# A change to a kernel

A Trainium2 kernel in raw Bass. Each change is traced through the code before it is run; then its result is given, and at the end why.

## The inputs

The reference program's inputs, by name, type and shape:

~~~text
x: float32 [2, 1024, 512]
ctx_1024: float32 [2, 2048, 512]
g_xattn: float32 [1]
g_ffn: float32 [1]
L0_xattn_cos: float32 [2048, 32]
L0_xattn_sin: float32 [2048, 32]
L0_xattn_ln_lat_g: float32 [512]
L0_xattn_ln_lat_b: float32 [512]
L0_xattn_ln_ctx_g: float32 [512]
L0_xattn_ln_ctx_b: float32 [512]
L0_xattn_Wq: float32 [512, 1024]
L0_xattn_Wkv: float32 [512, 2048]
L0_xattn_Wo: float32 [1024, 512]
L0_xattn_bo: float32 [512]
L0_ffn_rhs: float32 [512, 512]
~~~

## The kernel

This version passes the check below. Parts that the changes do not touch are left out, as marked.

~~~python
from contextlib import ExitStack
import concourse.bass as bass
from concourse import mybir
F32 = mybir.dt.float32
F32R = mybir.dt.float32r
BF16 = mybir.dt.bfloat16
ALU = mybir.AluOpType
ACT = mybir.ActivationFunctionType
AX = mybir.AxisListType
P = 128
BATCH = 2
NQ = 1024
NS = 2048
DIM = 512
HEADS = 16
DHEAD = 64
HALF = DHEAD // 2
INNER = HEADS * DHEAD
KT = DIM // P
CH = 512
CT = CH // P
QCH = BATCH * NQ // CH
CCH = BATCH * NS // CH
QUADS = HEADS // 4
PAIRS = HEADS // 2
ALLPAIRS = BATCH * PAIRS
STEPS = NS // P
OT = INNER // P
EPS = 1e-5
SCALE = DHEAD**-0.5
# ... lines 31 to 34 left out
def flamingo_kernel(
    nc: bass.Bass,
    x: bass.AP,
    context: bass.AP,
    g_xattn: bass.AP,
    g_ffn: bass.AP,
    cos_t: bass.AP,
    sin_t: bass.AP,
    affines: bass.AP,
    wq: bass.AP,
    wkv: bass.AP,
    wo: bass.AP,
    bo: bass.AP,
    rhs_t: bass.AP,
    out: bass.AP,
):
    q_scr = nc.dram_tensor("q_scr", (BATCH, INNER, 2, NQ), F32, kind="Internal").ap()
    k_scr = nc.dram_tensor("k_scr", (BATCH, QUADS, 4, P, NS), F32, kind="Internal").ap()
    v_scr = nc.dram_tensor("v_scr", (BATCH * NS, INNER), F32, kind="Internal").ap()
    sum_scr = nc.dram_tensor("sum_scr", (ALLPAIRS, 2, NQ), F32, kind="Internal").ap()
    rec_scr = nc.dram_tensor("rec_scr", (ALLPAIRS, 2, NQ), F32, kind="Internal").ap()
    o_scr = nc.dram_tensor("o_scr", (BATCH, INNER, NQ), F32, kind="Internal").ap()
    with ExitStack() as ctx:
        sb, _, sem = tools(nc, ctx)
        ident = sb("ident", [P, P])
        ident_bf = sb("ident_bf", [P, P], BF16)
        ones = sb("ones", [P, P])
        eps_col = sb("eps_col", [P, 1])
        gates = sb("gates", [P, 2])
        gate_tanh = sb("gate_tanh", [P, 2])
        with ExitStack() as early:
            esb, _, _ = tools(nc, early)
            w_stage = esb("w_stage", [P, 2, 2048])
# ... lines 68 to 85 stand in the diff
        with ExitStack() as stage:
            projections(nc, stage, x, context, cos_t, sin_t, affines, wq, wkv, q_scr, k_scr, v_scr,
                        ident, ident_bf, ones, eps_col, g_xattn, g_ffn, gates, gate_tanh, w_stage, raw, tok, load_pair,
                        v_stored)
        with ExitStack() as scratch:
            ssb, _, _ = tools(nc, scratch)
            rhs_raw = ssb("rhs_raw", [P, KT, DIM])
# ... lines 93 to 99 stand in the diff
                      rhs_raw, rhs_int, diag, bo_row, o_scr, ident, ident_bf, ones)
# ... lines 101 to 107 stand in the diff
        self.wo_lo = sb("wo_lo", [P, OT, DIM], F32R)
# ... lines 109 to 116 stand in the diff
        self.rec_sq = sb("rec_sq", [P, 2, NQ // P])
        self.o_loaded = [sem(f"o_loaded{i}") for i in range(2)]
        self.o_hi_made = sem("o_hi_made3")
        self.sum_copied = sem("sum_copied")
        self.sum_stored = sem("sum_stored")
        self.sum_in = sem("sum_in")
        self.rec_made = sem("rec_made")
        self.rec_stored = sem("rec_stored")
        self.rec_in = sem("rec_in")
        self.o_copied = sem("o_copied")
        self.o_made = sem("o_made")
        self.o_stored = sem("o_stored")
class PairEnds:
    def __init__(self, late, sum_scr, rec_scr, o_scr):
        self.late, self.sum_scr, self.rec_scr, self.o_scr = late, sum_scr, rec_scr, o_scr
    def store_sums(self, sp, n):
        late = self.late
        sp.wait_ge(late.sum_copied, n + 1)
        sp.dma_start(self.sum_scr[n], late.sum_row[0:P:DHEAD, :]).then_inc(late.sum_stored, 16)
    def load_sums(self, sp, n):
        late = self.late
# ... lines 138 to 141 left out
        late = self.late
# ... lines 143 to 145 left out
    def load_reciprocals(self, sp, n):
        late = self.late
        sp.wait_ge(late.rec_stored, 16 * (n + 1))
        for a in range(2):
            sp.dma_start(late.recip[a * DHEAD:(a + 1) * DHEAD, :],
                         self.rec_scr[n, a:a + 1, :].broadcast_to((DHEAD, NQ))).then_inc(late.rec_in, 16)
# ... lines 152 to 154 left out
    def store_output(self, sp, n, b, pair):
        late = self.late
        sp.wait_ge(late.o_made, 2 * (n + 1))
        sp.dma_start(self.o_scr[b, bass.ds(pair * P, P), :], late.o_out[:, :]).then_inc(late.o_stored, 16)
    def reciprocals(self, dve, n):
        late = self.late
        dve.wait_ge(late.sum_in, 16 * (n + 1))
        if not isinstance(n, int) or n >= 1:
            dve.wait_ge(late.rec_stored, 16 * n)
        dve.reciprocal(late.rec_sq[:, :, :], late.sum_sq[:, :, :]).then_inc(late.rec_made, 1)
    def normalise(self, eng, n, half):
        late = self.late
        cols = slice(half * NQ // 2, (half + 1) * NQ // 2)
        if half == 0:
            eng.wait_ge(late.rec_in, 32 * (n + 1))
            eng.wait_ge(late.o_copied, n + 1)
            if not isinstance(n, int) or n >= 1:
                eng.wait_ge(late.o_stored, 16 * n)
        eng.tensor_tensor(late.o_out[:, cols], late.o_raw[:, cols], late.recip[:, cols], ALU.mult
                          ).then_inc(late.o_made, 1)
def tools(nc, ctx):
    def sb(name, shape, dt=F32):
        return ctx.enter_context(nc.sbuf_tensor(name, shape, dt))
    def ps(name, shape, dt=F32):
        return ctx.enter_context(nc.psum_tensor(name, shape, dt))
    def sem(name):
        return ctx.enter_context(nc.semaphore(name))
    return sb, ps, sem
def split_product(pe, acc, stationary, moving, waits=((), (), ())):
    terms = [(s, m) for a, b in ((0, 0), (1, 0), (0, 1))
             for s, m in zip(stationary[a], moving[b], strict=True)]
    for n, (s, m) in enumerate(terms):
# ... lines 187 to 189 left out
        last = pe.matmul(acc, s, m, start=(n == 0), stop=(n == len(terms) - 1))
    return last
def projections(nc, ctx, x, context, cos_t, sin_t, affines, wq, wkv, q_scr, k_scr, v_scr,
                ident, ident_bf, ones, eps_col, g_xattn, g_ffn, gates, gate_tanh, w_stage, raw, tok, load_pair,
                v_stored):
    sb, ps, sem = tools(nc, ctx)
    WST = 2
    gains = sb("gains", [P, 4, KT])
    moments = sb("moments", [P, CT, 6])
# ... lines 199 to 201 left out
    meanvar = sb("meanvar", [P, CT, 2])
    std = sb("std", [P, CT])
    rstd = sb("rstd", [P, CT])
# ... lines 205 to 215 left out
    v_out = sb("v_out", [P, CT, INNER])
# ... lines 217 to 224 left out
    proj_ps = ps("proj_ps", [P, 4, CH])
    turn_ps = ps("turn_ps", [P, KT, CH])
    consts_set = sem("consts_set")
    ident_set = sem("ident_set")
    gains_in = sem("gains_in")
    gates_in = sem("gates_in")
    raw_in = [sem(f"raw_in{i}") for i in range(2)]
    rope_in = [sem(f"rope_in{i}") for i in range(2)]
    stage_in = [sem(f"stage_in{i}") for i in range(WST)]
# ... lines 234 to 240 stand in the diff
    rstd_made = sem("rstd_made")
    normed = sem("normed")
    front_moments_made = sem("front_moments_made")
    front_meanvar_made = sem("front_meanvar_made")
# ... lines 245 to 254 stand in the diff
    tok_lo_made = sem("tok_lo_made")
    q_summed = sem("q_summed")
    q_hi_made = sem("q_hi_made")
    q_lo_made = sem("q_lo_made")
    q_stored = [sem(f"q_stored{i}") for i in range(QSLOT)]
    v_summed = sem("v_summed")
# ... lines 261 to 266 left out
    k_lo_made = sem("k_lo_made")
    k_stored = [sem(f"k_stored{i}") for i in range(2)]
    MT = INNER // P
    IN_TURN = [(what, j) for j in range(QUADS) for what in "kv"]
    K_AHEAD = IN_TURN[:5] + [("k", 3), ("v", 2), ("v", 3)]
    def banks(what, j, order):
# ... lines 273 to 278 stand in the diff
        if isinstance(n, int) and n < QCH + 2:
            eng.wait_ge(q_summed, MT * (n - 1))
        else:
            eng.wait_ge(k_summed, QUADS * (n - QCH - 1))
    block = ctx.enter_context(nc.Block())
    @block.sync
    def _(sp):
        def load_chunk(n, slot, src):
            if not isinstance(n, int) or n >= 2:
                sp.wait_ge(turned, KT * (n - 1))
            sp.dma_start(raw[:, slot, :, :], src.rearrange("(t p) d -> p t d", p=P)).then_inc(raw_in[slot], 16)
        def load_rope(c, slot, s0):
            if not isinstance(c, int) or c >= 2:
                sp.wait_ge(k_rotated, 2 * QUADS * (c - 1))
            for f, table in enumerate((cos_t, sin_t)):
                for j in range(4):
                    sp.dma_start(rope[j * HALF:(j + 1) * HALF, slot, f, :],
                                 table[:, bass.ds(s0, CH)]).then_inc(rope_in[slot], 16)
        def load_stage(w):
# ... lines 298 to 309 left out
            else:
                row = (w - 2) * P
                for k in range(2):
                    sp.dma_start(w_stage[:, s, k * INNER:(k + 1) * INNER],
                                 wkv[row:row + P, k * INNER:(k + 1) * INNER]).then_inc(stage_in[s], 16)
        def store_q(n, m):
            g = MT * n + m
            s = g % QSLOT
            b, c0 = n * CH // NQ, n * CH % NQ
            for part, made, t in ((0, q_hi_made, q_hi), (1, q_lo_made, q_lo)):
                sp.wait_ge(made, g + 1)
                sp.dma_start(q_scr[b, m * P:(m + 1) * P, part, c0:c0 + CH],
# ... lines 322 to 331 stand in the diff
        load_chunk(1, 1, chunk_rows(1))
        load_stage(2)
        load_stage(3)
        for n in range(QCH):
            for m in range(MT):
                store_q(n, m)
# ... lines 338 to 343 left out
        def store_v(c, t, tok0):
            sp.wait_ge(v_copied, CT * c + t + 1)
            sp.dma_start(v_scr[bass.ds(tok0 + t * P, P), :], v_out[:, t, :]).then_inc(v_stored[t], 16)
        def store_k(c, quad, b, s0, part):
            s = quad % 2
            made, t = ((k_hi_made, k_hi), (k_lo_made, k_lo))[part]
            sp.wait_ge(made, QUADS * c + quad + 1)
            for half in range(2):
                sp.dma_start(k_scr[b, quad, 2 * part + half, :, bass.ds(s0, CH)],
                             t[:, s, half, :].bitcast(F32)).then_inc(k_stored[s], 16)
        def context_chunk(c, slot, ahead, order=IN_TURN):
            b, s0, tok0 = sp.snap(c // 4), sp.snap((c % 4) * CH), sp.snap(c * CH)
            for what, j in order:
# ... lines 357 to 365 left out
                if j == 2 and ahead:
                    load_chunk(c + QCH + 2, slot, context[bass.ds(tok0 + 2 * CH, CH), :])
# ... lines 368 to 375 left out
        for s in range(CT):
# ... lines 377 to 379 left out
        sp.wait_ge(turned, KT * (QCH + CCH))
# ... lines 381 to 388 left out
    def _(pool):
        pool.memset(ident[:, :], 0.0).then_inc(consts_set, 1)
# ... lines 391 to 395 left out
        for m in (ident, ident_bf):
# ... lines 397 to 406 left out
    def _(act):
        def split_weight(w):
            s = w % WST
            act.wait_ge(stage_in[s], 32 * (w // WST + 1))
            dst = wq_hi[:, w, :, :] if w < 2 else wkv_hi[:, w - 2, :]
            act.activation(dst, w_stage[:, s, :], ACT.Copy).then_inc(w_hi_made, 1)
# ... lines 413 to 419 stand in the diff
            which = 0 if isinstance(n, int) and n < QCH else 2
            if not isinstance(n, int) or n >= 1:
                act.wait_ge(tok_lo_made, n)
            for k in range(KT):
                act.wait_ge(turned, KT * n + k + 1)
                act.activation(tok[:, k, :], turn_ps[:, k, :], ACT.Identity, bias=gains[:, which + 1, k:k + 1],
                               scale=gains[:, which, k:k + 1]).then_inc(affine_made, 1)
        act.dma_start(gates[:, 0:1], g_xattn.broadcast_to((P, 1))).then_inc(gates_in, 16)
# ... lines 428 to 435 stand in the diff
        split_weight(1)
        for n in range(QCH):
            for m in range(MT):
                g = MT * n + m
                act.wait_ge(q_summed, g + 1)
                if g >= QSLOT:
                    act.wait_ge(q_stored[g % QSLOT], 32 * (g // QSLOT))
                act.activation(q_hi[:, g % QSLOT, :], proj_ps[:, g % 4, :], ACT.Copy).then_inc(q_hi_made, 1)
                if (n, m) == (0, 0):
                    sqrt(1)
                if m == 6 and n + 2 <= QCH:
                    sqrt(n + 2)
# ... lines 448 to 451 left out
        def context_chunk(c, slot, ahead, order=IN_TURN):
            if ahead:
                sqrt(c + QCH + 1)
            for what, j in order:
                if what == "k":
                    if isinstance(c, int) and c == 0 and j == 0:
# ... lines 458 to 461 left out
                    if not (isinstance(c, int) and c == 0 and j < 2):
# ... lines 463 to 465 left out
                act.wait_ge(v_summed, CT * c + j + 1)
                if not (isinstance(c, int) and c == 0):
# ... lines 468 to 474 left out
                context_chunk(2 * i + 2 - slot, slot, True)
        act.wait_ge(gates_in, 32)
        act.activation(gate_tanh[:, :], gates[:, :], ACT.Tanh)
        act.activation(warm[:, 1:2], eps_col[:, :], ACT.Exp)
        context_chunk(CCH - 1, 1, False, K_AHEAD)
    @block.vector
# ... lines 481 to 505 stand in the diff
            last.then_inc(normed, 1)
        def tok_split(n, slot):
            slot_read(dve, n)
            for half in range(2):
                rows = slice(half * KT // 2, (half + 1) * KT // 2)
                dve.wait_ge(affine_made, KT * n + rows.stop)
                last = dve.tensor_copy(tok_hi[:, slot, rows, :], tok[:, rows, :])
            last.then_inc(tok_hi_made, 1)
            dve.wait_ge(tok_hi_made, n + 1)
            dve.tensor_tensor(tok_lo[:, slot, :, :], tok[:, :, :], tok_hi[:, slot, :, :].bitcast(F32),
                              ALU.subtract).then_inc(tok_lo_made, 1)
        def wq_rest(w):
# ... lines 518 to 527 stand in the diff
        measure(1, 1)
        for n in range(QCH):
            slot = (n + 1) % 2
            for m in range(MT):
                g = MT * n + m
                dve.wait_ge(q_hi_made, g + 1)
                dve.tensor_tensor(q_lo[:, g % QSLOT, :], proj_ps[:, g % 4, :],
                                  q_hi[:, g % QSLOT, :].bitcast(F32), ALU.subtract).then_inc(q_lo_made, 1)
                if (n, m) == (0, 0):
                    normalise(1, 1)
                if m == 5 and n + 2 <= QCH:
                    measure(n + 2, n % 2)
                if m == 6 and n + 2 <= QCH:
                    normalise(n + 2, n % 2)
                if m == (4 if n == 0 else 3):
                    tok_split(n + 1, slot)
        def context_chunk(c, slot, ahead):
# ... lines 545 to 547 left out
            for j in range(QUADS):
# ... lines 549 to 551 left out
                for f, made in ((0, k_cos), (1, k_sin)):
                    last = dve.tensor_tensor(made[:, :, :], k_raw[:, s, :, :],
                                             rope[:, slot, f:f + 1, :].broadcast_to((P, 2, CH)), ALU.mult)
                last.then_inc(k_turning, 1)
                dve.wait_ge(k_turning, g + 1)
                if not (isinstance(c, int) and c == 0 and j < 2):
# ... lines 558 to 561 left out
                if not (isinstance(c, int) and c == 0 and j < 2):
# ... lines 563 to 567 left out
                if j == 0 and ahead:
                    normalise(c + QCH + 1, 1 - slot)
                if j == 1 and ahead:
                    tok_split(c + QCH + 1, 1 - slot)
        context_chunk(0, 0, True)
        with dve.Fori(0, CCH // 2 - 1) as i:
            for slot in (1, 0):
                context_chunk(2 * i + 2 - slot, slot, True)
        context_chunk(CCH - 1, 1, False)
# ... lines 577 to 598 stand in the diff
                g = MT * n + m
                if g >= 4:
                    pe.wait_ge(q_lo_made, g - 3)
                w, c0 = m // (MT // 2), m % (MT // 2) * P
                last = split_product(
                    pe, proj_ps[:, g % 4, :],
# ... lines 605 to 607 left out
                last.then_inc(q_summed, 1)
                if m == (4 if n == 0 else 3):
                    turn(n + 1, 1 - slot)
        pe.wait_ge(w_hi_made, 6)
        pe.wait_ge(wkv_lo_made, 4)
        def context_chunk(c, slot, ahead, order=IN_TURN):
            for what, j in order:
                if what == "k":
                    if order is K_AHEAD and j == 3:
                        pe.wait_ge(affine_made, KT * (QCH + CCH))
                    elif not (isinstance(c, int) and c == 0 and j == 0):
                        pe.wait_ge(k_copied, QUADS * c + j)
                    for half in range(2):
                        if isinstance(c, int) and c == 0 and j == 0:
                            pe.wait_ge(q_lo_made, QCH * MT - 1 + half)
                        cols = (2 * j + half) * P
                        last = split_product(
                            pe, banks(what, j, order)[:, half, :],
                            [[w[:, k, cols:cols + P] for k in range(KT)] for w in (wkv_hi, wkv_lo)],
                            [[t[:, slot, k, :] for k in range(KT)] for t in (tok_hi, tok_lo)],
                            [[(tok_hi_made, c + QCH + 1)], [], [(tok_lo_made, c + QCH + 1)]])
                    last.then_inc(k_summed, 1)
                    continue
                if not (isinstance(c, int) and c == 0 and j == 0) and not (order is K_AHEAD and j == 3):
                    pe.wait_ge(v_copied, CT * c + j)
                for half in range(2):
                    cols = INNER + half * CH
                    last = split_product(
                        pe, banks(what, j, order)[:, half, :],
                        [[t[:, slot, k, j * P:(j + 1) * P] for k in range(KT)] for t in (tok_hi, tok_lo)],
                        [[w[:, k, cols:cols + CH] for k in range(KT)] for w in (wkv_hi, wkv_lo)])
                last.then_inc(v_summed, 1)
                if j == 1 and ahead:
                    turn(c + QCH + 1, 1 - slot)
        context_chunk(0, 0, True)
        with pe.Fori(0, CCH // 2 - 1) as i:
            for slot in (1, 0):
                context_chunk(2 * i + 2 - slot, slot, True)
        context_chunk(CCH - 1, 1, False, K_AHEAD)
def attention(nc, ctx, load_pair, k_st, q_st, v_st, kqv_in, v_stored, late, ends, gate_tanh, wo, bo, rhs_t,
              rhs_raw, rhs_int, diag, bo_row, o_scr, ident, ident_bf, ones):
# ... lines 649 to 655 stand in the diff
    wo_raw = sb("wo_raw", [P, 2, DIM])
# ... lines 657 to 663 stand in the diff
    row_ps = sum_ps[:, 0:DIM]
    scored = sem("scored")
    exped = sem("exped")
    clipped = sem("clipped")
    added = sem("added")
    valued = sem("valued")
    summed = sem("summed")
    bo_in = sem("bo_in")
    wo_in = sem("wo_in")
    wo_hi_made = sem("wo_hi_made")
    wo_lo_made = sem("wo_lo_made")
    rhs_in = sem("rhs_in")
    rhs_step = sem("rhs_step")
    diag_made = sem("diag_made")
    rhs_turned = sem("rhs_turned")
# ... lines 679 to 685 stand in the diff
        return isinstance(n, int) and n < k
    def all_pairs(eng, body):
        body(0, 0)
        body(1, 1)
        with eng.Fori(1, ALLPAIRS // 2 - 1) as i:
            for slot in range(2):
                body(2 * i + slot, slot)
# ... lines 693 to 696 left out
    def _(sp):
        def load(n, slot, b, pair):
            quad, j = sp.snap(pair // 2), sp.snap((pair % 2) * 2)
            if not first(n, 2):
                sp.wait_ge(valued, STEPS * (n - 1))
            load_pair(sp, slot, b, quad, j, pair)
        for s in range(CT):
# ... lines 704 to 724 left out
        for t in range(2):
            sp.dma_start(late.o_in[:, t, :, :],
                         o_scr[0, :, t * P:(t + 1) * P].rearrange("(k p) n -> p k n", p=P)).then_inc(late.o_loaded[t], 16)
        ends.fetch_reciprocals(sp, ALLPAIRS - 2)
        ends.store_output(sp, ALLPAIRS - 2, BATCH - 1, PAIRS - 2)
    @block.tensor
    def _(pe):
# ... lines 732 to 746 stand in the diff
            pe.wait_ge(clipped, g + 1)
            if s == 0 and not first(n):
                pe.wait_ge(late.o_copied, n)
            for half in range(2):
                cols = slice(half * 512, (half + 1) * 512)
                for a in range(2):
                    rows = slice(a * DHEAD, (a + 1) * DHEAD)
                    last = pe.matmul(value_ps[rows, cols], v_st[slot][:, s, rows], prob[:, s % PSLOT, a, cols],
                                     start=(s == 0), stop=(s == STEPS - 1))
            last.then_inc(valued, 1)
        def sums(n, slot):
            pe.wait_ge(added, (STEPS - 1) * (n + 1))
# ... lines 759 to 761 left out
            for half in range(2):
                cols = slice(half * 512, (half + 1) * 512)
                for a in range(2):
                    last = pe.matmul(sum_ps[a * DHEAD:(a + 1) * DHEAD, cols], ones[:, 0:DHEAD],
                                     prob_sum[:, slot, a, cols], start=True, stop=True)
            last.then_inc(summed, 1)
        def pair(n, slot):
            scores(n, slot, 0)
            if not first(n):
                values(n - 1, 1 - slot, STEPS - 1)
            for s in range(1, STEPS):
# ... lines 773 to 776 left out
                if isinstance(n, int) and n == 1 and s == 9:
                    pe.wait_ge(rhs_step, KT + 2 + 3 * KT)
                    pe.wait_ge(late.sum_copied, 1)
                    for k in range(KT):
                        for t in range(KT):
                            last = pe.transpose(rhs_ps[:, k, t, :], rhs_int[:, t, k * P:(k + 1) * P], ident_bf[:, :])
                    last.then_inc(rhs_turned, 1)
                if isinstance(n, int) and n == 1 and s == 12:
                    pe.wait_ge(diag_made, KT)
                    pe.wait_ge(rhs_copied, 1)
                    for t in range(KT):
                        last = pe.matmul(row_ps[:, t * P:(t + 1) * P], ones[:, :], diag[:, t, :], start=True, stop=True)
                    last.then_inc(row_made, 1)
        all_pairs(pe, pair)
        values(ALLPAIRS - 1, 1, STEPS - 1)
        sums(ALLPAIRS - 1, 1)
# ... lines 793 to 806 stand in the diff
                act.wait_ge(late.o_made, 2 * n)
            act.activation(late.o_raw[:, :], value_ps[:, :], ACT.Copy).then_inc(late.o_copied, 1)
        def copy_sums(n):
            act.wait_ge(summed, n + 1)
            if not first(n):
                act.wait_ge(late.sum_stored, 16 * n)
            act.activation(late.sum_row[:, :], sum_ps[:, :], ACT.Copy).then_inc(late.sum_copied, 1)
        def pair(n, slot):
# ... lines 815 to 817 left out
            for s in range(1, STEPS):
# ... lines 819 to 821 left out
                if isinstance(n, int) and n == 0 and s in WO_STEPS:
# ... lines 823 to 825 left out
                if isinstance(n, int) and n == 0 and s == 14:
                    act.wait_ge(rhs_step, KT + 1)
                    for t in range(KT):
                        act.activation(diag[:, t, :], ident[:, :], ACT.Copy, scale=rhs_scale[:, t:t + 1]).then_inc(diag_made, 1)
                if isinstance(n, int) and n == 1 and s == 11:
                    act.wait_ge(rhs_turned, 1)
                    act.activation(late.rhs_qt[:, :, :], rhs_ps, ACT.Copy).then_inc(rhs_copied, 1)
                if isinstance(n, int) and n == 1 and s == 14:
                    act.wait_ge(row_made, 1)
                    act.activation(late.scale_row[:, :], row_ps, ACT.Copy).then_inc(row_copied, 1)
        all_pairs(act, pair)
# ... lines 837 to 841 left out
    def _(dve):
        def quantise_rhs(k):
# ... lines 844 to 855 left out
            if k in range(12, 12 + 3 * KT):
                op, t = divmod(k - 12, KT)
                row = rhs_raw[:, t, :]
                dve.wait_ge(rhs_step, KT + 2 if op == 0 else KT + 3 + (op - 1) * KT + t)
                if op == 0:
                    made = dve.tensor_scalar(row, row, rhs_inv[:, t:t + 1], ROUND, ALU.mult, ALU.add)
                elif op == 1:
                    made = dve.tensor_scalar(row, row, ROUND + INT8_MAX, ROUND - INT8_MAX, ALU.min, ALU.max)
                else:
                    made = dve.tensor_scalar(rhs_int[:, t, :], row, ROUND, None, ALU.subtract)
                made.then_inc(rhs_step, 1)
        def add_probs(n, slot, s):
            dve.wait_ge(clipped, STEPS * n + s + 1)
            total = prob_sum[:, slot, :, :]
            if s == 1:
                if not first(n, 2):
                    dve.wait_ge(summed, n - 1)
                dve.tensor_tensor(total, prob[:, 0, :, :], prob[:, 1, :, :], ALU.add).then_inc(added, 1)
            else:
                dve.wait_ge(added, (STEPS - 1) * n + s - 1)
                dve.tensor_tensor(total, total, prob[:, s % PSLOT, :, :], ALU.add).then_inc(added, 1)
        def pair(n, slot):
            for s in range(STEPS):
                tile = prob[:, s % PSLOT, :, :]
                dve.wait_ge(exped, 2 * (STEPS * n + s) + 2)
                dve.tensor_scalar(tile, tile, CLIP_LOW, CLIP_HIGH, ALU.max, ALU.min).then_inc(clipped, 1)
                behind = 0 if isinstance(n, int) and n == ALLPAIRS - 1 else 1
                if s == 0 and not first(n):
                    add_probs(n - 1, 1 - slot, STEPS - 1)
# ... lines 885 to 888 left out
                if s in (10, 13) and not first(n):
                    ends.normalise(dve, n - 1, s // 13)
                if first(n, 2):
                    quantise_rhs(STEPS * n + s)
        all_pairs(dve, pair)
    @block.gpsimd
    def _(pool):
        pool.wait_ge(bo_in, 16)
        pool.tensor_scalar(late.bo_gated[:, :], bo_row[:, :], gate_tanh[:, 0:1], None, ALU.mult)
        for w in range(WO_PIECES):
            rows = slice(2 * w, 2 * w + 2)
            pool.wait_ge(wo_hi_made, w + 1)
            pool.tensor_tensor(late.wo_lo[:, rows, :], wo_raw[:, :, :], late.wo_hi[:, rows, :].bitcast(F32),
                               ALU.subtract).then_inc(wo_lo_made, 1)
def output(nc, ctx, x, o_scr, out, late, ends, gate_tanh, ident_bf, eps_col):
    sb, ps, sem = tools(nc, ctx)
    TILES = BATCH * NQ // P
    TPB = NQ // P
# ... lines 907 to 931 left out
    wo_ps = ps("wo_ps", [P, 2, DIM])
    turn_ps = ps("turn3_ps", [P, 2, 2 * KT, P], BF16)
    ffn_ps = ps("ffn_ps", [P, 2, DIM])
# ... lines 935 to 941 left out
    meanvar_made = sem("meanvar_made3")
    std_made = sem("std_made3")
# ... lines 944 to 950 left out
    def first(t, k=1):
        return isinstance(t, int) and t < k
    def is_last(t):
        return isinstance(t, int) and t == TILES - 1
    def there(t):
        return not isinstance(t, int) or 0 <= t < TILES
    def all_turns(eng, turn):
        for t in range(PEELED):
            turn(t, [(t - k) % 2 for k in range(DEPTH + 1)])
        with eng.Fori(PEELED // 2, TILES // 2) as i:
            for j in range(2):
                turn(2 * i + j, [(j - k) % 2 for k in range(DEPTH + 1)])
        for t in range(TILES, TILES + DEPTH):
            turn(t, [(t - k) % 2 for k in range(DEPTH + 1)])
    def mid_slot(eng, t):
        return t % 4 if isinstance(t, int) else eng.snap(t % 4)
    block = ctx.enter_context(nc.Block())
    @block.sync
    def _(sp):
        def load_x(t, s, row):
            if not first(t, 2):
                sp.wait_ge(biased, t - 1)
            sp.dma_start(x_in[:, s, :], x[bass.ds(row, P), :]).then_inc(x_loaded[s], 16)
        def turn(t, slots):
            b, col, row = sp.snap(t // TPB), sp.snap((t % TPB) * P), sp.snap((t - 1) * P)
            s = slots[0]
            if there(t) and not first(t, 2):
                sp.wait_ge(o_lo_made, t - 1)
                sp.dma_start(late.o_in[:, s, :, :],
                             o_scr[b, :, bass.ds(col, P)].rearrange("(k p) n -> p k n", p=P)
                             ).then_inc(late.o_loaded[s], 16)
            if there(t - 1):
                load_x(t - 1, slots[1], row)
            if isinstance(t, int) and t in (1, 2, 4, 5):
                {1: ends.store_sums, 2: ends.load_sums, 4: ends.store_reciprocals,
                 5: ends.load_reciprocals}[t](sp, LAST)
            if isinstance(t, int) and t == TPB - 1:
                ends.store_output(sp, LAST, BATCH - 1, PAIRS - 1)
                sp.wait_ge(late.o_stored, 16 * ALLPAIRS)
        all_turns(sp, turn)
# ... lines 991 to 993 left out
    def _(pe):
        def turn(t, slots):
            terms = []
            if there(t - 1):
                s = slots[1]
                pe.wait_ge(late.o_hi_made, t)
                if not first(t - 1, 2):
                    pe.wait_ge(mid_made, t - 2)
                terms = [(o[:, s, k, :], w[:, k, :]) for o, w in
                         ((late.o_hi, late.wo_hi), (late.o_hi, late.wo_lo), (o_lo, late.wo_hi)) for k in range(OT)]
            def attend(part):
                for n in part:
                    last = pe.matmul(wo_ps[:, slots[1], :], *terms[n], start=(n == 0), stop=(n == 3 * OT - 1))
                return last
            if terms:
                attend(range(0, 2 * OT))
            if there(t - 3):
                s = slots[3]
                pe.wait_ge(int_made, t - 2)
                if not first(t - 3, 2):
                    pe.wait_ge(qt_copied, t - 4)
                for k in range(KT):
                    last = pe.transpose(turn_ps[:, s, k, :], y_int[:, s, k * P:(k + 1) * P], ident_bf[:, :])
                last.then_inc(int_turned, 1)
            if terms:
                pe.wait_ge(o_lo_made, t)
                attend(range(2 * OT, 3 * OT)).then_inc(attended, 1)
            if there(t - 3):
                pe.wait_ge(qt_copied, t - 2)
                if not first(t - 3, 2):
                    pe.wait_ge(z_made, t - 4)
                for k in range(KT):
                    last = pe.matmul(ffn_ps[:, s, :], y_qt[:, s, k, :], late.rhs_qt[:, k, :],
                                     start=(k == 0), stop=(k == KT - 1))
                last.then_inc(multiplied, 1)
        all_turns(pe, turn)
    @block.scalar
    def _(act):
        def turn(t, slots):
            if there(t) and not first(t):
                s = slots[0]
                act.wait_ge(late.o_loaded[s], 16 * (t // 2 + 1))
                if not first(t, 2):
                    act.wait_ge(attended, t - 1)
                act.activation(late.o_hi[:, s, :, :], late.o_in[:, s, :, :], ACT.Copy).then_inc(late.o_hi_made, 1)
            if there(t - 2):
                s = slots[2]
                act.wait_ge(meanvar_made, t - 1)
                act.activation(std[:, s, :], meanvar[:, s, 1:2], ACT.Sqrt, bias=eps_col[:, 0:1]).then_inc(std_made, 1)
            if there(t - 3):
                s = slots[3]
                act.wait_ge(int_turned, t - 2)
                if not first(t - 3, 2):
                    act.wait_ge(multiplied, t - 4)
                act.activation(y_qt[:, s, :, :], turn_ps[:, s, 0:KT, :], ACT.Copy).then_inc(qt_copied, 1)
            if there(t - 5):
                s = slots[5]
                row = act.snap((t - 5) * P)
                act.wait_ge(res_made, t - 4)
                act.dma_start(out[bass.ds(row, P), :], last_res[:, :] if is_last(t - 5) else res[:, s, :]
                              ).then_inc(res_stored[s], 16)
        act.activation(warm[:, :], eps_col[:, :], ACT.Sqrt)
        all_turns(act, turn)
    @block.vector
    def _(dve):
        def measure(t, slots):
# ... lines 1060 to 1071 left out
            dve.bn_aggr(meanvar[:, s, :], moments[:, :]).then_inc(meanvar_made, 1)
# ... lines 1073 to 1079 left out
        def quantise(t, slots):
            s, s4 = slots[2], mid_slot(dve, t - 2)
            base = CHAIN * (t - 2)
            dve.wait_ge(std_made, t - 1)
# ... lines 1084 to 1103 left out
        def turn(t, slots):
            if there(t - 2):
                measure(t, slots)
            if isinstance(t, int) and t == 3:
                ends.reciprocals(dve, LAST)
            ending = isinstance(t, int) and t == TILES + 1
            if there(t - 4) and not ending:
                finish(t, slots)
            if there(t - 2):
                quantise(t, slots)
            if ending:
                finish(t, slots)
        all_turns(dve, turn)
    @block.gpsimd
    def _(pool):
        def turn(t, slots):
            if there(t):
                s = slots[0]
                pool.wait_ge(late.o_hi_made, t + 1)
                pool.tensor_tensor(o_lo[:, s, :, :], late.o_in[:, s, :, :], late.o_hi[:, s, :, :].bitcast(F32),
                                   ALU.subtract).then_inc(o_lo_made, 1)
            if there(t - 1):
                s = slots[1]
                pool.wait_ge(x_loaded[s], 16 * ((t - 1) // 2 + 1))
                if not first(t - 1, 2):
                    pool.wait_ge(mid_made, t - 2)
                pool.tensor_tensor(x_bias[:, s, :], x_in[:, s, :], late.bo_gated[:, :], ALU.add).then_inc(biased, 1)
            if there(t - 4):
                s, s4 = slots[4], mid_slot(pool, t - 4)
                pool.wait_ge(z_made, t - 3)
                if not first(t - 4, 2) and not is_last(t - 4):
                    pool.wait_ge(res_stored[s], 16 * ((t - 4) // 2))
                pool.tensor_tensor(last_res[:, :] if is_last(t - 4) else res[:, s, :], z[:, s, :], x_mid[:, s4, :],
                                   ALU.add).then_inc(res_made, 1)
            if isinstance(t, int) and t == 5:
                for half in range(2):
                    ends.normalise(pool, LAST, half)
        all_turns(pool, turn)
def kernel(x, ctx_1024, g_xattn, g_ffn, L0_xattn_cos, L0_xattn_sin, L0_xattn_ln_lat_g, L0_xattn_ln_lat_b,
# ... lines 1143 to 1148 left out
    wk = wkv[:, :INNER].reshape(DIM, QUADS, 4, 2, HALF).transpose(0, 1, 3, 2, 4).reshape(DIM, INNER)
    affines = np.stack([np.asarray(v).reshape(KT, P) for v in (
        L0_xattn_ln_lat_g, L0_xattn_ln_lat_b, L0_xattn_ln_ctx_g, L0_xattn_ln_ctx_b)]).transpose(2, 0, 1)
    arrays = {
        "x_dram": np.asarray(x).reshape(BATCH * NQ, DIM),
# ... lines 1154 to 1169 left out
    result = nc.dram_tensor("out_dram", (BATCH * NQ, DIM), F32, kind="ExternalOutput").ap()
    flamingo_kernel(nc, *args, result)
    ran = run_bass_kernel_spmd(nc, [arrays], core_ids=[0])
    return ran.results[0]["out_dram"].reshape(BATCH, NQ, DIM)
~~~

## The check

Each version is built for the chip and then run in the instruction-level simulator with its race detector on. The run must end, and the outputs must be finite and agree with the reference within bounds. A version can fail by a data race, a semaphore race, a deadlock, NaN or inf, wrong values, a read of memory that it has not written, or a refusal by the build. The simulator fills memory that was never written with NaN and refuses most reads of bytes that still belong to an earlier tile. The race detector takes semaphore waits and drains, with what follows from them, as order. Queue order serves between TensorE's matmuls and transposes, except in the row-tile case below; on another engine it does not order a compute instruction's write after an earlier compute instruction's read, whatever the distance. It also counts as data races, when nothing orders them, two engines on one PSUM bank and 32-partition quadrant, reads included; two matmuls from different row tiles of one tiling mode into one bank and quadrant; and two Pool instructions in which different Q7 cores both read or both write the same 16 partitions, the cores being counted from each operand's start partition. A wait on an engine's compute instruction covers its earlier compute instructions. Most reads of SBUF or PSUM bytes last written under another tensor's name are refused, padding included.

## Change 1, to the kernel above

~~~diff
--- before.py
+++ after.py
@@ -68,18 +68,22 @@
             raw = esb("raw", [P, 2, CT, DIM])
             tok = esb("tok", [P, KT, CH])
         k_st = [sb("k_st0", [P, 2, NS], F32R)]
-        q_st = [sb("q_st0", [P, 2, 2, NQ], F32R)]
+        q_st = [sb("q_st0", [P, 2, NQ], F32R)]
         v_st = [sb("v_st0", [P, STEPS, P])]
+        o_raw = sb("o_raw", [P, NQ])
+        o_out = sb("o_out", [P, NQ])
         kqv_in = [sem(f"kqv_in{i}") for i in range(2)]
         v_stored = [sem(f"v_stored{i}") for i in range(CT)]
         def load_pair(sp, slot, b, quad, j, pair):
             for a in range(2):
-                for part in range(4):
-                    sp.dma_start(k_st[slot][part * HALF:(part + 1) * HALF, a, :].bitcast(F32),
-                                 k_scr[b, quad, part, bass.ds((j + a) * HALF, HALF), :]).then_inc(kqv_in[slot], 16)
-                for twice in range(2):
-                    sp.dma_start(q_st[slot][twice * DHEAD:(twice + 1) * DHEAD, a, :, :].bitcast(F32),
-                                 q_scr[b, bass.ds(pair * P + a * DHEAD, DHEAD), :, :]).then_inc(kqv_in[slot], 16)
+                for part in range(2):
+                    for half in range(2):
+                        row = a * DHEAD + half * HALF
+                        sp.dma_start(k_st[slot][row:row + HALF, part, :].bitcast(F32),
+                                     k_scr[b, quad, 2 * part + half, bass.ds((j + a) * HALF, HALF), :]
+                                     ).then_inc(kqv_in[slot], 16)
+            sp.dma_start(q_st[slot][:, :, :].bitcast(F32),
+                         q_scr[b, bass.ds(pair * P, P), :, :]).then_inc(kqv_in[slot], 16)
             sp.dma_start(v_st[slot][:, :, :],
                          v_scr[bass.ds(b * NS, NS), bass.ds(pair * P, P)].rearrange("(t p) d -> p t d", p=P)
                          ).then_inc(kqv_in[slot], 16)
@@ -93,7 +97,7 @@
             rhs_int = ssb("rhs_int", [P, KT, DIM], BF16)
             diag = ssb("diag", [P, KT, P])
             bo_row = ssb("bo_row", [P, DIM])
-        late = Late(sb, sem)
+        late = Late(sb, sem, o_raw, o_out)
         ends = PairEnds(late, sum_scr, rec_scr, o_scr)
         with ExitStack() as stage:
             attention(nc, stage, load_pair, k_st, q_st, v_st, kqv_in, v_stored, late, ends, gate_tanh, wo, bo, rhs_t,
@@ -101,7 +105,7 @@
         with ExitStack() as stage:
             output(nc, stage, x, o_scr, out, late, ends, gate_tanh, ident_bf, eps_col)
 class Late:
-    def __init__(self, sb, sem):
+    def __init__(self, sb, sem, o_raw, o_out):
         self.o_in = sb("o_in", [P, 2, OT, P])
         self.o_hi = sb("o_hi", [P, 2, OT, P], F32R)
         self.wo_hi = sb("wo_hi", [P, OT, DIM], F32R)
@@ -109,8 +113,8 @@
         self.rhs_qt = sb("rhs_qt", [P, KT, DIM], BF16)
         self.scale_row = sb("scale_row", [P, DIM])
         self.bo_gated = sb("bo_gated", [P, DIM])
-        self.o_raw = sb("o_raw", [P, NQ])
-        self.o_out = sb("o_out", [P, NQ])
+        self.o_raw = o_raw
+        self.o_out = o_out
         self.recip = sb("recip", [P, NQ])
         self.sum_row = sb("sum_row", [P, NQ])
         self.sum_sq = sb("sum_sq", [P, 2, NQ // P])
@@ -234,7 +238,7 @@
     w_hi_made = sem("w_hi_made")
     w_lo_made = sem("w_lo_made")
     wkv_lo_made = sem("wkv_lo_made")
-    front_in = sem("front_in")
+    front_in = [sem(f"front_in{i}") for i in range(CT)]
     moments_made = sem("moments_made")
     meanvar_made = sem("meanvar_made")
     std_made = sem("std_made")
@@ -245,10 +249,11 @@
     front_std_made = sem("front_std_made")
     front_rstd_made = sem("front_rstd_made")
     front_normed = sem("front_normed")
-    FRONT_TILES = 1
     CHUNK = (slice(0, CT), moments_made, meanvar_made, std_made, rstd_made, normed)
-    FRONT = (slice(0, FRONT_TILES), front_moments_made, front_meanvar_made, front_std_made, front_rstd_made, front_normed)
-    BACK = (slice(FRONT_TILES, CT),) + CHUNK[1:]
+    SINGLE = [(slice(t, t + 1), front_moments_made, front_meanvar_made, front_std_made, front_rstd_made, front_normed)
+              for t in range(CT)]
+    WARM_EARLY = 56
+    WARM_LATE = 10
     turned = sem("turned")
     affine_made = sem("affine_made")
     tok_hi_made = sem("tok_hi_made")
@@ -273,6 +278,8 @@
         first_bank = 2 if what == "k" else 0
         acc = turn_ps if order is K_AHEAD and j == 3 else proj_ps
         return acc[:, first_bank:first_bank + 2, :]
+    def turns_before(n, part):
+        return part[0].start if part is not CHUNK else n - 1
     def slot_read(eng, n):
         if isinstance(n, int) and n < 2:
             return
@@ -322,10 +329,8 @@
                              t[:, s, :].bitcast(F32)).then_inc(q_stored[s], 16)
         def chunk_rows(n):
             return x[n * CH:(n + 1) * CH, :] if n < QCH else context[(n - QCH) * CH:(n - QCH + 1) * CH, :]
-        for tiles, arrived in ((FRONT[0], front_in), (BACK[0], raw_in[0])):
-            sp.dma_start(raw[:, 0, tiles, :],
-                         x[tiles.start * P:tiles.stop * P, :].rearrange("(t p) d -> p t d", p=P)
-                         ).then_inc(arrived, 16)
+        for t in range(CT):
+            sp.dma_start(raw[:, 0, t, :], x[t * P:(t + 1) * P, :]).then_inc(front_in[t], 16)
         sp.dma_start(gains[:, :, :], affines).then_inc(gains_in, 16)
         load_stage(0)
         load_stage(1)
@@ -413,7 +418,7 @@
         def sqrt(n, part=CHUNK):
             tiles, _, meanvar_made, std_made, _, _ = part
             twice = isinstance(n, int) and n < QCH
-            act.wait_ge(meanvar_made, n + 1)
+            act.wait_ge(meanvar_made, turns_before(n, part) + 1)
             act.activation(std[:, tiles], meanvar[:, tiles, 1], ACT.Sqrt, bias=(eps_sq if twice else eps_col)[:, 0:1],
                            scale=1.0 + EPS if twice else 1.0).then_inc(std_made, 1)
         def affine(n):
@@ -428,8 +433,8 @@
         act.dma_start(gates[:, 1:2], g_ffn.broadcast_to((P, 1))).then_inc(gates_in, 16)
         act.wait_ge(consts_set, 5)
         act.activation(warm[:, 0:1], eps_col[:, :], ACT.Sqrt)
-        sqrt(0, FRONT)
-        sqrt(0, BACK)
+        for part in SINGLE:
+            sqrt(0, part)
         split_weight(0)
         act.wait_ge(gains_in, 16)
         affine(0)
@@ -481,25 +486,23 @@
     def _(dve):
         def measure(n, slot, part=CHUNK):
             tiles, moments_made, meanvar_made, _, _, _ = part
-            if part is FRONT:
-                dve.wait_ge(front_in, 16)
+            if part is CHUNK:
+                dve.wait_ge(raw_in[slot], 16 * (n // 2 + slot))
             else:
-                dve.wait_ge(raw_in[slot], 16 * chunk_turn(n))
+                dve.wait_ge(front_in[tiles.start], 16)
             for t in range(CT)[tiles]:
                 last = dve.bn_stats(moments[:, t, :], raw[:, slot, t, :])
             last.then_inc(moments_made, 1)
-            dve.wait_ge(moments_made, n + 1)
+            dve.wait_ge(moments_made, turns_before(n, part) + 1)
             dve.memset(spacer[:, :], 0.0)
             for t in range(CT)[tiles]:
                 last = dve.bn_aggr(meanvar[:, t, :], moments[:, t, :])
             last.then_inc(meanvar_made, 1)
-        def chunk_turn(n):
-            return n // 2 + 1
         def normalise(n, slot, part=CHUNK):
             tiles, _, _, std_made, rstd_made, normed = part
-            dve.wait_ge(std_made, n + 1)
+            dve.wait_ge(std_made, turns_before(n, part) + 1)
             dve.reciprocal(rstd[:, tiles], std[:, tiles]).then_inc(rstd_made, 1)
-            dve.wait_ge(rstd_made, n + 1)
+            dve.wait_ge(rstd_made, turns_before(n, part) + 1)
             for t in range(CT)[tiles]:
                 last = dve.tensor_scalar(raw[:, slot, t, :], raw[:, slot, t, :], meanvar[:, t, 0:1],
                                          rstd[:, t:t + 1], ALU.subtract, ALU.mult)
@@ -518,10 +521,11 @@
             dve.wait_ge(w_hi_made, w + 1)
             dve.tensor_tensor(wq_lo[:, w, :, :], w_stage[:, w, :].rearrange("p (t c) -> p t c", c=WQ_COLS),
                               wq_hi[:, w, :, :].bitcast(F32), ALU.subtract).then_inc(w_lo_made, 1)
-        for part in (FRONT, BACK):
+        for i, part in enumerate(SINGLE):
             measure(0, 0, part)
-        for part in (FRONT, BACK):
-            normalise(0, 0, part)
+            if i:
+                normalise(0, 0, SINGLE[i - 1])
+        normalise(0, 0, SINGLE[-1])
         wq_rest(0)
         tok_split(0, 0)
         wq_rest(1)
@@ -577,22 +581,27 @@
     @block.tensor
     def _(pe):
         def turn(n, slot):
-            parted = isinstance(n, int) and n == 0
-            if parted:
-                pe.wait_ge(front_normed, 1)
-                for k in range(KT):
-                    for t in range(FRONT_TILES):
-                        pe.transpose(turn_ps[:, k, t * P:(t + 1) * P], raw[:, slot, t, k * P:(k + 1) * P], ident[:, :])
-            pe.wait_ge(normed, n + 1)
+            pe.wait_ge(normed, n)
             for k in range(KT):
-                if not isinstance(n, int) or n >= 1:
-                    pe.wait_ge(affine_made, KT * (n - 1) + k + 1)
-                for t in range(FRONT_TILES if parted else 0, CT):
+                pe.wait_ge(affine_made, KT * (n - 1) + k + 1)
+                for t in range(CT):
                     last = pe.transpose(turn_ps[:, k, t * P:(t + 1) * P], raw[:, slot, t, k * P:(k + 1) * P],
                                         ident[:, :])
                 last.then_inc(turned, 1)
+        def keep_busy(times):
+            for i in range(times):
+                pe.transpose(proj_ps[:, 3, 0:P], ident[:, :], ident[:, :])
+        def turn_singles():
+            for t in range(CT):
+                pe.wait_ge(front_normed, t + 1)
+                for k in range(KT):
+                    last = pe.transpose(turn_ps[:, k, t * P:(t + 1) * P], raw[:, 0, t, k * P:(k + 1) * P], ident[:, :])
+                    if t == CT - 1:
+                        last.then_inc(turned, 1)
         pe.wait_ge(ident_set, 2)
-        turn(0, 0)
+        keep_busy(WARM_EARLY)
+        turn_singles()
+        keep_busy(WARM_LATE)
         for n in range(QCH):
             slot = n % 2
             for m in range(MT):
@@ -649,7 +658,7 @@
     sb, ps, sem = tools(nc, ctx)
     PSLOT = 4
     k_st.append(sb("k_st1", [P, 2, NS], F32R))
-    q_st.append(sb("q_st1", [P, 2, 2, NQ], F32R))
+    q_st.append(sb("q_st1", [P, 2, NQ], F32R))
     v_st.append(sb("v_st1", [P, STEPS, P]))
     prob = sb("prob", [P, PSLOT, 2, NQ])
     prob_sum = sb("prob_sum", [P, 2, 2, NQ])
@@ -657,7 +666,7 @@
     rhs_amax = sb("rhs_amax", [P, KT])
     rhs_scale = sb("rhs_scale", [P, KT])
     rhs_inv = sb("rhs_inv", [P, KT])
-    score_ps = ps("score_ps", [P, 2, NQ])
+    score_ps = ps("score_ps", [P, 2, 2, NQ // 2])
     value_ps = ps("value_ps", [P, NQ])
     sum_ps = ps("sum_ps", [P, NQ])
     rhs_ps = sum_ps[:, :].bitcast(BF16).rearrange("p (k t c) -> p k t c", k=KT, t=KT)
@@ -679,7 +688,8 @@
     rhs_copied = sem("rhs_copied")
     row_made = sem("row_made")
     row_copied = sem("row_copied")
-    KQV = 16 * 13
+    KQV = 16 * 10
+    TERMS = ((0, 0), (1, 0), (0, 1))
     WO_PIECES = OT // 2
     WO_STEPS = (3, 9, 11, 13)
     def first(n, k=1):
@@ -732,15 +742,16 @@
         def scores(n, slot, s):
             if s == 0:
                 pe.wait_ge(kqv_in[slot], KQV * (n // 2 + 1))
-            for a in range(2):
-                g = 2 * (STEPS * n + s) + a
+            for half in range(2):
+                g = 2 * (STEPS * n + s) + half
                 if not (first(n) and s == 0):
                     pe.wait_ge(exped, g - 1)
-                for half in range(2):
-                    cols = slice(half * 512, (half + 1) * 512)
-                    for part in range(2):
-                        last = pe.matmul(score_ps[:, a, cols], k_st[slot][:, a, s * P:(s + 1) * P],
-                                         q_st[slot][:, a, part, cols], start=(part == 0), stop=(part == 1))
+                cols = slice(half * 512, (half + 1) * 512)
+                for t, (k_part, q_part) in enumerate(TERMS):
+                    for a in range(2):
+                        rows = slice(a * DHEAD, (a + 1) * DHEAD)
+                        last = pe.matmul(score_ps[:, half, a, :], k_st[slot][rows, k_part, s * P:(s + 1) * P],
+                                         q_st[slot][rows, q_part, cols], start=(t == 0), stop=(t == len(TERMS) - 1))
                 last.then_inc(scored, 1)
         def values(n, slot, s):
             g = STEPS * n + s
@@ -793,14 +804,15 @@
     @block.scalar
     def _(act):
         def exps(n, s):
-            for a in range(2):
+            for half in range(2):
                 g = STEPS * n + s
-                act.wait_ge(scored, 2 * g + a + 1)
+                cols = slice(half * 512, (half + 1) * 512)
+                act.wait_ge(scored, 2 * g + half + 1)
                 if not (first(n) and s < PSLOT):
                     act.wait_ge(valued, g - PSLOT + 1)
                     behind = max(s - PSLOT, 1) if s >= PSLOT else s - PSLOT + 1
                     act.wait_ge(added, (STEPS - 1) * n + behind)
-                act.activation(prob[:, s % PSLOT, a, :], score_ps[:, a, :], ACT.Exp, scale=SCALE).then_inc(exped, 1)
+                act.activation(prob[:, s % PSLOT, :, cols], score_ps[:, half, :, :], ACT.Exp, scale=SCALE).then_inc(exped, 1)
         def copy_values(n):
             act.wait_ge(valued, STEPS * (n + 1))
             if not first(n):
~~~

### Trace

1. Hunks in order.
- Allocations: `q_st0` shrinks to [P,2,NQ]. `o_raw` and `o_out` move beside it. `load_pair` now stacks heads on partitions.
- `Late` takes `o_raw` and `o_out`.
- `front_in` becomes four semaphores. FRONT/BACK become `SINGLE`, and `turns_before` shifts the CHUNK counts.
- Sync: four one-tile loads of chunk 0, with none on `raw_in[0]`.
- ACT `sqrt`, DVE `measure`/`normalise` and their opening order follow `SINGLE`.
- PE: `turn_singles` and `keep_busy` (into `proj_ps` bank 3).
- Attention: `q_st1`, the shape of `score_ps`, `KQV`, `scores` and `exps`.

2. Space and aliasing. The `early` stack closes before `k_st` is allocated, so the new names appear to lie on its bytes: `w_stage` 16384, `raw` 16384, `tok` 8192, or 40960. The old set was k 16384, q 16384, v 8192 = 40960. The new set is 16384+8192+8192+4096+4096 = 40960, so projection tensors still begin past `tok`. Attention loses 8 KiB in `q_st1`, and `Late` allocates 8 KiB less, so nothing grows.

3. Can the first load overwrite live `raw`? `q_st0` now covers the first half of `raw`, `v_st0` the second, and `o_raw`/`o_out` cover `tok`. The load site is among the left-out lines. In `load_pair` the q transfer precedes v on the same issuing engine in both versions, and the old q transfer already covered all of `raw`. Whatever wait protected it also stands before the new v transfer. The printed `sp.wait_ge(turned, KT * (QCH + CCH))` is 48, the last transpose of the last chunk, which ends all reads of `raw`. `o_raw` is first written by ACT `copy_values` in attention, a later block, and covers all 128 by 1024 elements before `normalise` reads it.

4. Load layout. `store_k` writes `k_scr[b, quad, 2 * part + half, ...]`, with four heads of 32 rows. The new destination row is `a * DHEAD + half * HALF`: 0, 32, 64, 96, for part 0 (high) and 1 (low), so all partitions and both parts are written. `q_scr[b, pair*P : +P]` gives [P,2,NQ], with row a*64+d. K row a*64+half*32+i pairs with q row of the same number, as the old stacking did within a head. DMA count: 8 k + 1 q + 1 v = 10, so `KQV = 16 * 10` agrees.

5. Chunk 0 arrival. `front_in[t]` receives 16 from one DMA and is awaited at 16. Then `raw_in[0]` counts chunks 2, 4, ... and `raw_in[1]` counts 1, 3, .... The wait `16 * (n // 2 + slot)` gives n=1: 16; n=2: 16; n=3: 32; n=4: 32; n=11: 96, being chunks 1,3,5,7,9,11. All agree.

6. Statistics counts. For `SINGLE[t]` the target is t+1 on the front semaphores; for CHUNK it is n. Chunk 1 waits `moments_made >= 1`, and only chunk 1 can have made that. `sqrt(1)`, `std_made`, `rstd_made` and PE `normed >= n` follow the same shift. No call `turn(0, ...)` remains: the first is `turn(1, 1)`.

7. Do DVE operations overwrite something still being read? `normalise` of tile t waits for ACT's std, which waited for that tile's `bn_aggr`; this covers the earlier `bn_stats` read of `raw` and the `meanvar` value. The reciprocal is followed by a wait at t+1. Columns differ between tiles. Before `measure(1, 1)` rewrites `moments` and `meanvar`, `tok_split(0, 0)` waits `affine_made`, whose chain runs through `turned` and `front_normed >= 4`; this covers the last `tensor_scalar`. ACT's `sqrt(1)` rewriting `std` waits for `measure(1)`, later on DVE than every reciprocal of chunk 0. These are closed by waits, not queue position.

8. Is there a cycle in the opening? DVE does measure 0, measure 1, normalise 0, measure 2, normalise 1, measure 3, normalise 2, normalise 3. Normalise 0 needs std 1, which needs meanvar 1, already issued. ACT takes parts in the same order. PE waits `front_normed` 1 to 4 in turn. No wait points backward.

9. PE turn of chunk 0. For t=0..2 nothing increments `turned`; for t=3 each k does. ACT reading bank k after `turned >= k+1` finds PE only on later banks, and PE's in-order completion (the Trainium skill's TensorE page) covers t=0..2. `turn(1)` waits `affine_made >= k+1` before rewriting bank k. Reloading `raw` slot 0 for chunk 2 waits `turned >= 4`, after the last transpose of t=3.

10. `keep_busy`. Source `ident` is awaited by `ident_set >= 2`. The target is bank 3 of `proj_ps`, full-array fp32. ACT first reads that bank for g=3, after a product with `start=True` on the same engine overwrote it. PE order serves between those writes, all from the same full row tile. Bits left set are cleared by that start.

11. Row tiles in `scores`. a=0 uses rows 0–63, a=1 rows 64–127, so these are different row tiles. Do they meet in a bank? `score_ps` is [P,2,2,512]: bank = 2*half + a. a=0 writes banks 0 and 2, a=1 banks 1 and 3, so never the same. The skill's PSUM page forbids different row tiles of one tiling mode in one bank × quadrant at the same time; that is respected on all trips. All three terms of a group stay in one bank and one row tile, first with start, third with stop. The moving operand is 512 wide; operands start at the same partition, 0 or 64.

12. Score handshakes. g=0 and 1 do not wait; g=2 waits `exped >= 1`; g=3 waits 2; g=511 waits 510. Each is the exp of the same half one step earlier. ACT reads banks 2*half and 2*half+1 after `scored >= 2g+half+1`, while PE may only write the other pair. `scored` sits on the last a=1 matmul; in-order completion covers the a=0 ones.

13. `exps` output. Input [P,2,512], output `prob[:, s % PSLOT, :, cols]` [P,2,512]; two halves cover both heads. DVE clips after both (`exped` +2), and the slot reuse waits are unchanged. Dropping low×low leaves only a second-order residual.

14. Forecast. No fault is found. The riskiest new access is the pair of row tiles in `scores`, closed by `score_ps[:, half, a, :]` giving each tile its own bank. What remains is the left-out load site and build acceptance of F32R on 64-row tiles, on which the Trainium skill does not say. A pass is expected.

Verdict before the run: it passes the check (chance of passing: 86 in 100).

### Result

The version passed the check. It also gave the right result on a Trainium2 chip.

## Why change 1 passed

A near version deadlocked:

~~~text
DeadlockException: Deadlock detected!
simulate(): machine quiescent with 22 timeline(s) still parked — deadlock:
  core 0 I-1145: parked on SemWait { wait: SyncWait { sync_type: semaphore, id: 110, ant_name: Some("raw_in0"), wait_mode: sem_ge_imm, wait_value: Some(32), wait_reg: None }, receive_overhead_ns: 7 }
  core 0 I-1935: parked on SemWait { wait: SyncWait { sync_type: semaphore, id: 139, ant_name: Some("q_lo_made"), wait_mode: sem_ge_imm, wait_value: Some(7), wait_reg: None }, receive_overhead_ns: 12 }
[cut]
~~~

From that version to this one:

~~~diff
--- before.py
+++ after.py
@@ -488,5 +488,5 @@
             tiles, moments_made, meanvar_made, _, _, _ = part
             if part is CHUNK:
-                dve.wait_ge(raw_in[slot], 16 * chunk_turn(n))
+                dve.wait_ge(raw_in[slot], 16 * (n // 2 + slot))
             else:
                 dve.wait_ge(front_in[tiles.start], 16)
@@ -499,6 +499,4 @@
                 last = dve.bn_aggr(meanvar[:, t, :], moments[:, t, :])
             last.then_inc(meanvar_made, 1)
-        def chunk_turn(n):
-            return n // 2 + 1
         def normalise(n, slot, part=CHUNK):
             tiles, _, _, std_made, rstd_made, normed = part
~~~

The easiest place to break is the count on `raw_in`. Chunk 0 now arrives as four one-tile loads on `front_in[t]`, so `raw_in[0]` starts at chunk 2 while `raw_in[1]` still starts at chunk 1. The line `dve.wait_ge(raw_in[slot], 16 * (n // 2 + slot))` follows this: chunks 1 and 2 ask for 16, chunks 3 and 4 for 32, chunk 11 for 96.

The near version kept `n // 2 + 1`. For chunk 2 that is 32 on `raw_in0`, which holds at most 16 then. The next increment on that slot is chunk 4's load, and `load_chunk` first waits for `turned` at 12, which depends on chunk 2 being measured. The message shows this: I-1145 is parked on `raw_in0` at 32, likely DVE in `measure(2, 0)`.

That call follows the `q_lo` of g=5, so `q_lo_made` stops at 6. I-1935, parked on it at 7, fits `store_q(0, 6)` on sync or PE at g=10; the message does not say which. The rule comes from the code: a wait must count only the increments its semaphore receives.

The trace in hindsight. The forecast was right. Step 5 decided it: "n=1: 16; n=2: 16; n=3: 32; n=4: 32", the very count the near version got wrong for even chunks. Step 3 rests partly on the left-out load site ("Whatever wait protected it also stands before the new v transfer"). The result settles that doubt, and also whether the build takes F32R matmuls on 64-row operands. The separate banks of step 11 and the space sum of 40960 recount correctly.

To carry over. When a change moves one load off a shared per-slot semaphore, recount every later wait on it by slot: the slot that lost its first increment needs one fewer, the other slot does not.
